# A change to a kernel

A Trainium2 kernel in raw Bass. Each change is traced through the code before it is run; then its result is given, and at the end why.

## The inputs

From the reference program:

~~~python
kernel_name = 'mk_lm_tower_d1_tok_ids2048_r4_bf9a18'
~~~

The reference program's inputs, by name, type and shape:

~~~text
x: int32 [16, 512]
L0_tok_weight: float32 [8000, 64]
L0_attn_gamma: float32 [512]
L0_attn_beta: float32 [512]
L0_attn_W_in: float32 [512, 384]
L0_attn_b_in: float32 [384]
L0_attn_W_out: float32 [128, 512]
L0_attn_b_out: float32 [512]
L0_attn_W_skip: float32 [512, 512]
L0_attn_b_skip: float32 [512]
L0_ffn_w_fc: float32 [2048, 512]
L0_ffn_w_proj: float32 [512, 2048]
~~~

## The kernel

This version passes the check below. Parts that the changes do not touch are left out, as marked.

~~~python
from contextlib import ExitStack
import numpy as np
import concourse.bass as bass
from concourse import mybir
ALU = mybir.AluOpType
ACT = mybir.ActivationFunctionType
AX = mybir.AxisListType.X
F32 = mybir.dt.float32
BF16 = mybir.dt.bfloat16
U32 = mybir.dt.uint32
P = 128
SEQS, TOK, EMB = 16, 512, 64
D = TOK
S = 128
KT = TOK // P
KD = D // P
GATES = 3 * S
HID = 4 * D
PAIRS = SEQS // 2
PHASES = 4
HPP = HID // PHASES
HC = HPP // P
UNITS = PHASES * PAIRS
# ... lines 24 to 26 left out
NB = UW // QB
# ... lines 28 to 30 left out
SHRINKS = [float(np.float32(s)) for s in np.linspace(0.4, 1.0, 16)]
NS = len(SHRINKS)
EPS = 1e-5
ZR = 3
Z_BANK = (0, 1, 6)
SLOTS = NS + 3
SHRINK_SLOTS = ((0, 1), (2, 3), (4, 5), (6, 7, 8), (9, 10), (11, 12, 13), (14, 15), (16, 17, 18))
RING = 3
def build(nc, ids, table, gamma, beta, w_in, b_in, w_out, b_out, w_skip, b_skip, w_fc, w_proj, out):
    ctx = ExitStack()
    with ctx:
# ... lines 42 to 45 left out
        xt_dram = nc.dram_tensor("xt_dram", [SEQS, P, 2 * KD * TOK], BF16).ap()
        acc_dram = nc.dram_tensor("acc_dram", [SEQS, P, KT * D], F32).ap()
        ident = sb("ident", [P, P])
        ones_mean = sb("ones_mean", [P, P])
# ... lines 50 to 55 left out
        shrink_val = sb("shrink_val", [P, NS])
        shrink_rank = sb("shrink_rank", [P, NS])
        idx = sb("idx", [P, SEQS * KT], U32)
        wc = sb("wc", [P, KT, GATES + D])
        w_out_sb = sb("w_out_sb", [P, D])
        gamma_sb = sb("gamma_sb", [P, KD])
        beta_sb = sb("beta_sb", [P, KD])
        b_in_sb = sb("b_in_sb", [P, 3])
        c_in = sb("c_in", [P, 3])
        ones_bf = sb("ones_bf", [P, P], BF16)
        bias3 = sb("bias3", [P, D], BF16)
# ... lines 67 to 69 left out
        emb_t = sb("emb_t", [P, TOK])
        emb_c = sb("emb_c", [P, KT, 2, EMB])
        lhs = sb("lhs", [P, 2, TOK])
        rhs = sb("rhs", [P, 2, D])
        gate_w = sb("gate_w", [P, 2, GATES])
        gate_x = sb("gate_x", [P, TOK])
        cov = sb("cov", [P, 2, EMB])
        quad = sb("quad", [P, KT, 2, EMB])
        scaled = sb("scaled", [P, 2, KT, 2, EMB])
        var1 = sb("var1", [P, KT, 2])
        stat = sb("stat", [P, 8, KT, 2])
        mix = sb("mix", [P, 2, 4, TOK])
        gate_y = sb("gate_y", [P, 2, TOK])
        bn6 = sb("bn6", [P, 2 * KT, 6])
        mean_var = sb("mean_var", [P, 2 * KT, 2])
        table_seen = sb("table_seen", [P, 1])
        stats_seen = sb("stats_seen", [P, 4])
# ... lines 87 to 94 stand in the diff
        w_raw = sb("w_raw", [P, UW])
        w_norm = sb("w_norm", [P, UW])
        q_mag = sb("q_mag", [P, RING, UW])
        q_int = sb("q_int", [P, RING, UW], BF16)
        q_dif = sb("q_dif", [P, RING, UW])
        err = sb("err", [P, NS, NB])
        pick = sb("pick", [P, 2, NS, NB])
        qs = sb("qs", [P, 8, NB])
        w_scaled = sb("w_scaled", [P, UW])
        w_clip = sb("w_clip", [P, UW])
        w_q = sb("w_q", [P, UW])
        g_hi = sb("g_hi", [P, ZR, TOK], BF16)
        g_lo = sb("g_lo", [P, ZR, TOK], BF16)
        mlp_f32 = mix[:].rearrange("p e j t -> p (e j) t")
        relu_z = mlp_f32[:, 0:ZR, :]
        act_g = mlp_f32[:, ZR:2 * ZR, :]
        bias_f32 = mlp_f32[:, 0:4, :]
        bias_bf = xt[:, 0, 0, 0:3, :]
        bank = [ctx.enter_context(nc.psum_tensor(f"bank{i}", [P, 512], F32)) for i in range(8)]
        Q_BANK = R1_BANK = 7
        QUAD_BANK = R12_BANK = 0
        PROJ_BANK, SKIP_BANK = 1, 3
        COV_BANK = SWAP_BANK = 2
# ... lines 118 to 120 left out
        XT_BANK = (6, 4, 5, 0, 6, 4, 5, 6)
        consts_in = sem("consts_in")
        idx_in = sem("idx_in")
        pool_const = sem("pool_const")
        zero_gate = sem("zero_gate")
        bias_part = sem("bias_part")
        bias_done = sem("bias_done")
        cin_ps = sem("cin_ps")
        wg_ready = sem("wg_ready")
        wmean_ps = sem("wmean_ps")
        wc_ready = sem("wc_ready")
        cin_ready = sem("cin_ready")
# ... lines 133 to 159 left out
        xt_ps = sem("xt_ps")
        xf_ready = sem("xf_ready")
        xt_hi = sem("xt_hi")
        xt_lo = sem("xt_lo")
        stored = [sem("stored0"), sem("stored1")]
# ... lines 165 to 184 left out
        x_in = [sem("x_in0"), sem("x_in1")]
        acc_in = [sem("acc_in0"), sem("acc_in1")]
# ... lines 187 to 204 left out
        def w_load(eng, u):
            eng.dma_start(w_next[:, 0:HALF], w_fc[bass.ds(u, 1), :, :].rearrange("a p n -> p (a n)")).then_inc(w_in_sem, 16)
            eng.dma_start(w_next[:, HALF:UW], w_proj[bass.ds(u, 1), :, :].rearrange("a p n -> p (a n)")).then_inc(w_in_sem, 16)
# ... lines 208 to 211 left out
        def act_round(act, u, s):
            if s == 0:
                act.wait_ge(q_norm, u + 1)
            if s >= RING:
                act.wait_ge(q_int_ready, u * (NS - 1) + s - RING + 1)
            act.activation(q_mag[:, s % RING, :], w_norm[:], ACT.Identity, bias=magic[:, 0:1],
                           scale=1.0 / SHRINKS[s]).then_inc(q_rounded, 1)
        def act_square(act, u, s):
            act.wait_ge(q_dif_ready, u * NS + s + 1)
            act.activation(q_dif[:, s % RING, :], q_dif[:, s % RING, :], ACT.Square).then_inc(q_sq_ready, 1)
        def act_shrink(act, u, s):
            if s == 0:
                act_round(act, u, 0)
            if 2 <= s < NS + 2:
                act_square(act, u, s - 2)
            if s + 1 < NS:
                act_round(act, u, s + 1)
        def slot(t, u):
            return t[:, bass.ds(u + 1, 1), :].rearrange("p a n -> p (a n)")
# ... lines 231 to 237 left out
        def dve_norm(dve, u, n=1):
# ... lines 239 to 242 left out
            dve_link(dve, dve.tensor_scalar(qs[:, 1, :], qs[:, 0, :], 1e-8, 1.0 / QMAX, ALU.max, ALU.mult), base, n + 2)
            dve_link(dve, dve.reciprocal(qs[:, 2, :], qs[:, 1, :]), base, n + 3)
            dve.tensor_tensor(blocks(w_norm[:]), blocks(w_norm[:]), per_block(qs[:, 2, :]), ALU.mult).then_inc(q_norm, 1)
        def dve_shrink(dve, u, s):
            if s < NS - 1:
                dve.wait_ge(q_rounded, u * NS + s + 1)
                dve.tensor_scalar(q_int[:, s % RING, :], q_mag[:, s % RING, :], MAGIC + QMAX, MAGIC, ALU.min,
                                  ALU.subtract).then_inc(q_int_ready, 1)
            if 1 <= s < NS + 1:
                r = s - 1
                if r >= RING:
                    dve.wait_ge(err_ready, u * NS + r - RING + 1)
                if r < NS - 1:
                    dve.wait_ge(q_int_ready, u * (NS - 1) + r + 1)
                    dve.scalar_tensor_tensor(out=q_dif[:, r % RING, :], in0=q_int[:, r % RING, :], scalar=SHRINKS[r],
                                             in1=w_norm[:], op0=ALU.mult, op1=ALU.subtract).then_inc(q_dif_ready, 1)
                else:
                    dve.wait_ge(q_rounded, u * NS + r + 1)
                    dve.scalar_tensor_tensor(out=q_dif[:, r % RING, :], in0=q_mag[:, r % RING, :], scalar=MAGIC,
                                             in1=w_norm[:], op0=ALU.subtract, op1=ALU.subtract).then_inc(q_dif_ready, 1)
            if 3 <= s < NS + 3:
                r = s - 3
                dve.wait_ge(q_sq_ready, u * NS + r + 1)
                dve.tensor_reduce(err[:, r, :], blocks(q_dif[:, r % RING, :]), AX, ALU.add).then_inc(err_ready, 1)
        def dve_select(dve, u):
            base = u * QSTEPS
            by_block = err[:].rearrange("p s b -> p b s")
            dve.wait_ge(err_ready, u * NS + NS)
            dve_link(dve, dve.tensor_reduce(qs[:, 3, :], by_block, AX, ALU.min), base, 6)
            least = qs[:, 3, :].unsqueeze(1).to_broadcast([P, NS, NB])
            rank = shrink_rank[:].unsqueeze(2).to_broadcast([P, NS, NB])
            value = shrink_val[:].unsqueeze(2).to_broadcast([P, NS, NB])
            dve_link(dve, dve.tensor_tensor(pick[:, 0, :, :], err[:], least, ALU.is_equal), base, 7)
            dve_link(dve, dve.tensor_tensor(pick[:, 1, :, :], pick[:, 0, :, :], rank, ALU.mult), base, 8)
            dve_link(dve, dve.tensor_reduce(qs[:, 4, :], pick[:, 1, :, :].rearrange("p s b -> p b s"), AX, ALU.max), base, 9)
            first = qs[:, 4, :].unsqueeze(1).to_broadcast([P, NS, NB])
            dve_link(dve, dve.tensor_tensor(pick[:, 0, :, :], pick[:, 1, :, :], first, ALU.is_equal), base, 10)
            dve_link(dve, dve.tensor_tensor(pick[:, 1, :, :], pick[:, 0, :, :], value, ALU.mult), base, 11)
            dve_link(dve, dve.tensor_reduce(qs[:, 5, :], pick[:, 1, :, :].rearrange("p s b -> p b s"), AX, ALU.max), base, 12)
            dve_link(dve, dve.tensor_tensor(qs[:, 6, :], qs[:, 5, :], qs[:, 1, :], ALU.mult), base, 13)
            dve.reciprocal(qs[:, 7, :], qs[:, 6, :]).then_inc(scale_ready, 1)
        def dve_clip(dve, m, n=5):
            dve.wait_ge(w_scaled_ready, m + 1)
            dve_link(dve, dve.tensor_scalar(w_clip[:], w_scaled[:], MAGIC, MAGIC + QMAX, ALU.add, ALU.min), m * QSTEPS, n)
            dve.tensor_scalar(w_scaled[:], w_clip[:], MAGIC - QMAX, MAGIC, ALU.max, ALU.subtract).then_inc(clip_ready, 1)
        def dve_weights(dve, m):
            dve.wait_ge(w_hi_ready, m + 1)
            dve.tensor_tensor(slot(w_lo, m - 1), bank[Q_BANK][:], slot(w_hi, m - 1), ALU.subtract).then_inc(w_lo_ready, 1)
# ... lines 291 to 293 left out
        def pool_dequant(pool, m, base, n):
            pool.wait_ge(clip_ready, m + 1)
            pool_link(pool, pool.tensor_tensor(blocks(w_clip[:]), blocks(w_scaled[:]), per_block(qs[:, 6, :]), ALU.mult), base, n)
            pool_link(pool, pool.tensor_tensor(w_clip[:], w_clip[:], w_raw[:], ALU.subtract), base, n + 1)
            pool.tensor_tensor(w_q[:], w_raw[:], w_clip[:], ALU.add).then_inc(w_q_ready, 1)
        def pool_keep(pool, u):
            pool.wait_ge(w_q_ready, u + 1)
            pool.wait_ge(w_in_sem, u * 32 + 32)
            pool.tensor_tensor(w_raw[:], w_next[:], one[:].to_broadcast([P, UW]), ALU.mult).then_inc(w_kept, 1)
        def pool_scale(pool, u):
            pool.wait_ge(scale_ready, u + 1)
            pool.tensor_tensor(blocks(w_scaled[:]), blocks(w_raw[:]), per_block(qs[:, 7, :]), ALU.mult).then_inc(w_scaled_ready, 1)
        def pe_weights(pe, m):
            pe.wait_ge(w_q_ready, m + 1)
            for k in range(UT):
                last = pe.transpose(bank[Q_BANK][:, k * P:(k + 1) * P], w_q[:, k * P:(k + 1) * P], ident[:])
            last.then_inc(w_t_ps, 1)
        block = ctx.enter_context(nc.Block())
        @block.sync
        def _(sp):
            sp.dma_start(idx[:], ids).then_inc(idx_in, 16)
            w_load(sp, 0)
            w_in_v = w_in.rearrange("(k p) n -> p k n", p=P)
            w_skip_v = w_skip.rearrange("(k p) n -> p k n", p=P)
            sp.dma_start(wc[:, :, 0:GATES], w_in_v).then_inc(consts_in, 16)
            sp.dma_start(wc[:, :, GATES:GATES + D], w_skip_v).then_inc(consts_in, 16)
            sp.dma_start(gamma_sb[:], gamma).then_inc(consts_in, 16)
            sp.dma_start(beta_sb[:], beta).then_inc(consts_in, 16)
            sp.dma_start(b_in_sb[:], b_in).then_inc(consts_in, 16)
# ... lines 323 to 339 stand in the diff
            def load_acc(g, e):
                sp.dma_start(res[:, e].rearrange("p k d -> p (k d)"),
                             acc_dram[bass.ds(g, 1), :, :].rearrange("a p n -> p (a n)")).then_inc(acc_in[e], 16)
            def after_group(n, g, g_next, e, to_out):
                if g_next is not None:
                    sp.wait_ge(z_ps, n * 2 * HC + (e + 1) * HC)
                    load_x(g_next, e)
                sp.wait_ge(o_added, n * 2 * KT + KT * (e + 1) + KT)
                if to_out:
                    sp.dma_start(out[bass.ds(g, 1), :, :].rearrange("a (k p) d -> p (a k) d", p=P),
                                 res[:, e]).then_inc(acc_out[e], 16)
                else:
                    sp.dma_start(acc_dram[bass.ds(g, 1), :, :].rearrange("a p n -> p (a n)"),
                                 res[:, e].rearrange("p k d -> p (k d)")).then_inc(acc_out[e], 16)
# ... lines 354 to 369 stand in the diff
            pool.wait_ge(pool_pro, 1)
            pool.affine_select(out=ident[:], in_=ident[:], compare_op=ALU.not_equal, fill=1.0, base=0,
                               pattern=[[-1, P]], channel_multiplier=1).then_inc(pool_const, 1)
            pool.memset(ones_bf[:], 1.0)
            pool.memset(ones_mean[:], 1.0 / TOK).then_inc(pool_const, 1)
            pool.memset(magic[:], MAGIC).then_inc(pool_const, 1)
            for s in range(NS):
                pool.memset(shrink_val[:, s:s + 1], SHRINKS[s])
                pool.memset(shrink_rank[:, s:s + 1], float(NS - s)).then_inc(pool_const, 1)
            for t in (w_raw, w_q):
                pool.memset(t[:], 0.0)
            pool.memset(w_scaled[:], 0.0).then_inc(w_scaled_ready, 1)
            pool.memset(eps[:], EPS)
            pool.memset(neg_one[:], -1.0)
            pool.memset(one[:], 1.0)
            pool.memset(neg_half[:], -0.5).then_inc(pool_pro, 1)
            pool.wait_ge(pool_pro, 2)
            def gather(p, e):
                if e == 0:
                    pool.tensor_copy(idx_now[:], idx[:, bass.ds(p * 2 * KT, 2 * KT)]).then_inc(idx_ready, 1)
                    pool.wait_ge(idx_ready, p + 1)
                    pool.tensor_tensor(idx_seen[:], neg_one[:, 0:1], neg_one[:, 0:1], ALU.mult)
                for k in range(KT):
                    pool.indirect_dma_start(emb_next[:, k, e, :], None, table,
                                            bass.IndirectOffsetOnAxis(ap=idx_now[:, e * KT + k:e * KT + k + 1], axis=0)
                                            ).then_inc(emb_in, 16)
            def take_embeddings(p):
                pool.wait_ge(emb_in, p * 2 * KT * 16 + 2 * KT * 16)
                pool.tensor_tensor(emb3[:, :, 0:2, :], emb_next[:], one[:].unsqueeze(2).unsqueeze(3).to_broadcast([P, KT, 2, EMB]),
                                   ALU.mult).then_inc(next_copied, 1)
                pool.tensor_tensor(emb3[:, :, 2, :], emb_next[:, :, 0, :], one[:].unsqueeze(2).to_broadcast([P, KT, EMB]),
                                   ALU.mult).then_inc(emb3_ready, 1)
# ... lines 402 to 404 left out
            def rsqrt_pair(base):
                pool_link(pool, pool.tensor_tensor(stat[:, 0], var1[:], eps[:], ALU.add), base, 1)
                pool_link(pool, pool.tensor_tensor(stat[:, 1], stat[:, 0], neg_half[:], ALU.pow), base, 2)
                pool_link(pool, pool.tensor_tensor(stat[:, 2], var1[:], stat[:, 1], ALU.mult), base, 3)
                pool_link(pool, pool.tensor_tensor(stat[:, 3], stat[:, 2], stat[:, 1], ALU.mult), base, 4)
                pool_link(pool, pool.tensor_tensor(stat[:, 4], stat[:, 3], eps[:], ALU.add), base, 5)
                pool_link(pool, pool.tensor_tensor(stat[:, 5], stat[:, 4], neg_half[:], ALU.pow), base, 6)
                pool.tensor_tensor(stat[:, 6], stat[:, 5], stat[:, 1], ALU.mult).then_inc(r12_ready, 1)
            def scale_embeddings(p):
                for which, r in ((1, 1), (0, 6)):
                    if r == 6:
                        pool.wait_ge(r12_ready, p + 1)
                    pool.tensor_tensor(scaled[:, which], emb3[:, :, 0:2, :], stat[:, r].unsqueeze(3).to_broadcast([P, KT, 2, EMB]),
                                       ALU.mult).then_inc(scaled_ready, 1)
            def rsqrt_mlp(i, e, base):
                pool.wait_ge(mv_ready, i * 2 + e + 1)
                mv = mean_var[:, e * KT:(e + 1) * KT, :]
                pool_link(pool, pool.tensor_tensor(stat3[:, e, 0, :], mv[:, :, 1], eps[:, :, 0], ALU.add), base, 1)
                pool_link(pool, pool.tensor_tensor(stat3[:, e, 1, :], stat3[:, e, 0, :], neg_half[:, :, 0], ALU.pow), base, 2)
                pool.tensor_tensor(stat3[:, e, 2, :], mv[:, :, 0], neg_one[:], ALU.mult).then_inc(r3_part, 1)
                pool.wait_ge(r3_part, i * 2 + e + 1)
                pool.tensor_tensor(stat3[:, e, 3, :], stat3[:, e, 2, :], stat3[:, e, 1, :], ALU.mult).then_inc(r3_ready, 1)
            def normalise(i, e):
                pool.wait_ge(r3_ready, 2 * i + e + 1)
                pool.wait_ge(h2_sb, 2 * KT * i + (e + 1) * KT)
                pool.tensor_tensor(stats_seen[:, 2 + e:3 + e], neg_one[:, 0:1], neg_one[:, 0:1], ALU.mult)
                for k in range(KT):
                    last = pool.tensor_scalar(mix[:, e, k, :], res[:, e, k, :], stat3[:, e, 1, k:k + 1], stat3[:, e, 3, k:k + 1],
                                              ALU.mult, ALU.add)
                last.then_inc(x2_ready, 1)
# ... lines 435 to 447 left out
            def mixer_step(i, front, more):
                base = i * POOL_STEPS + FRONT_STEPS
                for e in range(2):
                    pool.wait_ge(scan_done, 2 * i + e + 1)
                    pool.wait_ge(tanh_ready, 2 * i + e + 1)
                    pool.tensor_tensor(gate_y[:, e, :], mix[:, e, 3, :], gate_y[:, e, :], ALU.mult).then_inc(y_ready, 1)
                pool_dequant(pool, i, base, 1)
                pool_keep(pool, i)
                if more:
                    pool.wait_ge(emb3_ready, i + 2)
                    gather(i + 2, 0)
                rsqrt_mlp(i, 0, base + 2)
                normalise(i, 0)
                if front:
                    pool.wait_ge(var1_ready, i + 2)
                    rsqrt_pair(base + 4)
                    scale_embeddings(i + 1)
                rsqrt_mlp(i, 1, base + (10 if front else 4))
# ... lines 466 to 473 stand in the diff
                    pool.wait_ge(scaled_ready, 2 * i + 4)
                    take_embeddings(i + 2)
                pool_scale(pool, i)
            with pool.Fori(0, PAIRS - 2) as i:
                mixer_step(i, True, True)
            mixer_step(PAIRS - 2, True, False)
            mixer_step(PAIRS - 1, False, False)
            def low_part(n, k):
                pool.wait_ge(g_hi_ready, n * 2 * HC + k + 1)
                pool.tensor_tensor(g_lo[:, k % ZR, :], act_g[:, k % ZR, :], g_hi[:, k % ZR, :], ALU.subtract).then_inc(g_lo_ready, 1)
            def mlp_step(n, finish, quant):
                m = n + PAIRS
                if finish:
                    pool_dequant(pool, m, n * TAIL_STEPS + PAIRS * POOL_STEPS, 1)
                low_part(n, 0)
                if quant:
                    pool_keep(pool, m)
                for k in range(1, 2 * HC):
                    low_part(n, k)
                if quant:
                    pool_scale(pool, m)
            for ph in range(PHASES - 1):
                with pool.Fori(0, PAIRS) as i:
                    mlp_step(i + ph * PAIRS, True, True)
            mlp_step((PHASES - 1) * PAIRS, True, False)
            with pool.Fori(1, PAIRS) as i:
                mlp_step(i + (PHASES - 1) * PAIRS, False, False)
        @block.tensor
        def _(pe):
            pe.wait_ge(consts_in, 8 * 16)
            pe.wait_ge(pool_const, 3 + NS)
            for j in range(3):
                for k in range(KD):
# ... lines 507 to 520 stand in the diff
                pe.wait_ge(emb3_ready, p + 1)
                for k in range(KT):
                    last = pe.transpose(bank[Q_BANK][:, k * P:(k + 1) * P], tile(k), ident[:])
                last.then_inc(et_ps, 1)
            def mean(p):
                pe.wait_ge(emb3_ready, p + 1)
                for k in range(KT):
                    last = pe.matmul(bank[COV_BANK][:, 0:P], ones_mean[:], tile(k), start=(k == 0), stop=(k == KT - 1))
                last.then_inc(mean_ps, 1)
            def covariance(p):
                pe.wait_ge(emb_c_ready, p + 1)
                for k in range(KT):
                    both = emb_c[:, k].rearrange("p a b -> p (a b)")
                    last = pe.matmul(bank[COV_BANK][:, P:2 * P], both, both, start=(k == 0), stop=(k == KT - 1))
                last.then_inc(cov_ps, 1)
            def quadratic(p):
                pe.wait_ge(et_sb, p + 1)
                pe.wait_ge(cov_sb, p + 1)
                for k in range(KT):
                    last = pe.matmul(bank[QUAD_BANK][:, k * P:(k + 1) * P], emb_t[:, k * P:(k + 1) * P],
                                     cov[:].rearrange("p a b -> p (a b)"), start=True, stop=True)
                last.then_inc(quad_ps, 1)
            def project():
                for k in range(KT):
                    pe.matmul(bank[PROJ_BANK][:, 0:GATES], tile(k), wc[:, k, 0:GATES], start=(k == 0), stop=(k == KT - 1))
                    last = pe.matmul(bank[SKIP_BANK][:], tile(k), wc[:, k, GATES:GATES + D], start=(k == 0), stop=(k == KT - 1))
                last.then_inc(proj_ps, 1)
                for k in range(KT):
                    last = pe.transpose(bank[SWAP_BANK][:, k * P:(k + 1) * P], tile(k, 1), ident[:])
                last.then_inc(swap_ps, 1)
            def transpose_scaled(p):
                for b, which in ((R1_BANK, 1), (R12_BANK, 0)):
                    pe.wait_ge(scaled_ready, 2 * p + 2 - which)
                    for k in range(KT):
                        last = pe.transpose(bank[b][:, k * P:(k + 1) * P], scaled[:, which, k].rearrange("p a b -> p (a b)"), ident[:])
# ... lines 556 to 564 stand in the diff
                for k in range(KT):
                    m = e * KT + k
                    o = bank[TILE_BANK[m % TR]][:]
                    if m >= TR:
                        pe.wait_ge(h2_sb, 2 * KT * i + m - TR + 1)
                    pe.matmul(o, ones_bf[:], bias3[:], start=True, stop=False)
                    pe.matmul(o, lhs[:, e, k * P:(k + 1) * P], rhs[:, e, :], start=False, stop=False)
                    pe.matmul(o, gate_y[:, e, k * P:(k + 1) * P], w_out_sb[:], start=False, stop=True).then_inc(h2_ps, 1)
            def transpose_x(i, e, front):
                pe.wait_ge(x2_ready, 2 * i + e + 1)
                for d in range(KD):
                    m = e * KD + d
                    if m < TR:
                        pe.wait_ge(h2_sb, 2 * KT * i + 2 * KT - TR + 1 + m)
                    elif m == KD - 1:
                        if front:
                            pe.wait_ge(var1_ready, i + 2)
                    else:
# ... lines 583 to 595 stand in the diff
                    for j in range(3):
                        pe.matmul(bank[GATE_BANK[e][j]][:], gate_w[:, e, j * S:(j + 1) * S], gate_x[:],
                                  start=True, stop=True).then_inc(gates_ps, 1)
                if front:
                    transpose_embeddings(i + 1)
                    covariance(i + 1)
                residual(i, 0)
                if front:
                    pe.wait_ge(y_ready, 2 * i + 2)
                    quadratic(i + 1)
                pe_weights(pe, i)
                residual(i, 1)
                transpose_x(i, 0, front)
                if front:
                    project()
                    pe.wait_ge(w_lo_ready, i + 1)
                    pe.wait_ge(xt_lo, 2 * KD * i + 2 * KD)
                    transpose_scaled(i + 1)
                transpose_x(i, 1, front)
            with pe.Fori(0, PAIRS - 1) as i:
                mixer_step(i, True)
            mixer_step(PAIRS - 1, False)
            def up(n, unit0, e, c):
                if c == 0:
                    pe.wait_ge(x_in[e], n * 16 + 16)
                z = bank[Z_BANK[(e * HC + c) % ZR]][:]
                for d in range(KD):
                    at, t = unit0 + 1 + 2 * c + d // 2, d % 2
                    hi, lo = w_hi[:, at, t * P:(t + 1) * P], w_lo[:, at, t * P:(t + 1) * P]
                    pe.matmul(z, hi, xt[:, e, 0, d, :], start=(d == 0), stop=False)
                    pe.matmul(z, hi, xt[:, e, 1, d, :], start=False, stop=False)
                    last = pe.matmul(z, lo, xt[:, e, 0, d, :], start=False, stop=(d == KD - 1))
                last.then_inc(z_ps, 1)
            def down(n, unit0, e, c):
# ... lines 630 to 640 left out
                for k in range(KT):
                    o = bank[2 + k][:].rearrange("p (a b) -> p a b", b=HALF)
                    last = pe.matmul(o, g_lo[:, j % ZR, k * P:(k + 1) * P], w_h, start=False, stop=(c == HC - 1))
                    if c == HC - 1:
                        last.then_inc(o_ps, 1)
            def mlp_step(ph, n, finish):
                def ups(*js):
                    for j in js:
                        up(n, ph * PAIRS, *divmod(j, HC))
                def downs(*js):
                    for j in js:
                        down(n, ph * PAIRS, *divmod(j, HC))
                ups(0, 1, 2)
                downs(0)
                if finish:
                    pe_weights(pe, n + PAIRS)
                downs(1)
                if finish:
                    pe.wait_ge(w_lo_ready, n + PAIRS + 1)
                ups(3, 4)
                for j in range(5, 2 * HC):
# ... lines 662 to 667 stand in the diff
                    with pe.Fori(0, PAIRS) as i:
                        mlp_step(ph, i + ph * PAIRS, True)
                else:
                    mlp_step(ph, ph * PAIRS, True)
                    with pe.Fori(1, PAIRS) as i:
                        mlp_step(ph, i + ph * PAIRS, False)
        @block.scalar
        def _(act):
# ... lines 676 to 682 stand in the diff
            def take_et(p):
                act.wait_ge(et_ps, p + 1)
                act.activation(emb_t[:], bank[Q_BANK][:], ACT.Copy).then_inc(et_sb, 1)
            def own(e):
                return slice(e * EMB, (e + 1) * EMB)
            def take_cov(p):
                act.wait_ge(cov_ps, p + 1)
                for e in range(2):
                    last = act.activation(cov[own(e), e, :], bank[COV_BANK][own(e), P + e * EMB:P + (e + 1) * EMB], ACT.Copy,
                                          scale=1.0 / (EMB * D))
                last.then_inc(cov_sb, 1)
            def take_projections(p):
                act.wait_ge(proj_ps, p + 1)
                for e in range(2):
                    act.activation(gate_w[own(e), e, :], bank[PROJ_BANK][own(e), 0:GATES], ACT.Copy, scale=0.125)
                    act.activation(rhs[own(e), e, :], bank[SKIP_BANK][own(e), :], ACT.Copy, scale=0.125)
            def take_swapped(p):
                act.wait_ge(swap_ps, p + 1)
                for e in range(2):
                    act.activation(lhs[own(1 - e), e, :], bank[SWAP_BANK][own(1 - e), :], ACT.Copy)
                    last = act.activation(rhs[own(1 - e), e, :], bank[SWAP_BANK][own(1 - e), :], ACT.Copy, scale=0.125)
                last.then_inc(front_ready, 1)
            def take_scaled(p):
                act.wait_ge(scaled_ps, 2 * p + 1)
                for e in range(2):
                    act.activation(lhs[own(e), e, :], bank[R1_BANK][own(e), :], ACT.Copy)
                act.wait_ge(scaled_ps, 2 * p + 2)
                act.activation(gate_x[:], bank[R12_BANK][:], ACT.Copy)
            def take_residual(i, m):
                e, k = divmod(m, KT)
                if k == 0:
                    act.wait_ge(stage_free[e], i + 1)
                act.wait_ge(h2_ps, 2 * KT * i + m + 1)
                act.activation(res[:, e, k, :], bank[TILE_BANK[m % TR]][:], ACT.Copy).then_inc(h2_sb, 1)
            def high_parts(i, e, slices):
                for d in slices:
# ... lines 719 to 725 stand in the diff
            take_projections(0)
            take_scaled(0)
            take_swapped(0)
            def mixer_step(i, front):
                act.activation(table_seen[:], magic[:], ACT.Sigmoid)
                act_shrink(act, i, 0)
                act_shrink(act, i, 1)
                for e in range(2):
                    b0, _, b2 = GATE_BANK[e]
                    act.wait_ge(gates_ps, 6 * i + 3 * e + 3)
                    act.activation(mix[:, e, 0, :], bank[b0][:], ACT.Sigmoid, bias=c_in[:, 0:1]).then_inc(alpha_ready, 1)
                    if e == 0:
                        act.wait_ge(xt_lo, 2 * KD * i + KD)
                    act.activation(gate_y[:, e, :], bank[b2][:], ACT.Tanh, bias=c_in[:, 2:3]).then_inc(tanh_ready, 1)
                    if front and e == 0:
                        take_et(i + 1)
                    act_shrink(act, i, 2 + e)
# ... lines 743 to 760 left out
                high_parts(i, 0, range(KD))
# ... lines 762 to 775 left out
                for s in range(16, SLOTS):
                    act_shrink(act, i, s)
            with act.Fori(0, PAIRS - 1) as i:
# ... lines 779 to 794 left out
            for ph in range(PHASES - 1):
                if ph < PHASES - 2:
                    with act.Fori(0, PAIRS) as i:
                        mlp_step(i + ph * PAIRS, True, True, True)
                else:
                    with act.Fori(0, PAIRS - 1) as i:
                        mlp_step(i + ph * PAIRS, True, True, True)
                    mlp_step(ph * PAIRS + PAIRS - 1, True, True, False)
            mlp_step((PHASES - 1) * PAIRS, True, False, False)
            with act.Fori(1, PAIRS) as i:
                mlp_step(i + (PHASES - 1) * PAIRS, False, False, False)
        @block.vector
        def _(dve):
            dve.memset(qs[:], 0.0)
            for e in range(2):
                dve.memset(gate_w[(1 - e) * EMB:(2 - e) * EMB, e, :], 0.0)
                dve.memset(cov[(1 - e) * EMB:(2 - e) * EMB, e, :], 0.0)
# ... lines 812 to 817 stand in the diff
                bias_step[0] += 1
                dve.wait_ge(bias_part, bias_step[0])
            bias_link(dve.tensor_tensor(bias_f32[:, 2, :], bias_f32[:, 0, :], bias_f32[:, 1, :], ALU.add))
            bias_link(dve.tensor_copy(bias_bf[:, 0, :], bias_f32[:, 2, :]))
            bias_link(dve.tensor_tensor(bias_f32[:, 3, :], bias_f32[:, 2, :], bias_bf[:, 0, :], ALU.subtract))
            bias_link(dve.tensor_copy(bias_bf[:, 1, :], bias_f32[:, 3, :]))
            bias_link(dve.tensor_tensor(bias_bf[:, 2, :], bias_f32[:, 3, :], bias_bf[:, 1, :], ALU.subtract))
            for part in range(3):
# ... lines 826 to 843 stand in the diff
                dve.wait_ge(mean_ps, p + 1)
                mean = bank[COV_BANK][:, 0:P].rearrange("p (a b) -> p a b", b=EMB).unsqueeze(1).to_broadcast([P, KT, 2, EMB])
                dve.tensor_tensor(emb_c[:], emb3[:, :, 0:2, :], mean, ALU.subtract).then_inc(emb_c_ready, 1)
            def variance(p):
                dve.wait_ge(quad_ps, p + 1)
                dve.tensor_tensor(quad[:], bank[QUAD_BANK][:].rearrange("p (k a b) -> p k a b", a=2, b=EMB), emb3[:, :, 0:2, :],
                                  ALU.mult).then_inc(quad_done, 1)
                dve.wait_ge(quad_done, p + 1)
                dve.tensor_reduce(var1[:], quad[:], AX, ALU.add).then_inc(var1_ready, 1)
            def statistics(i, m):
                dve.wait_ge(h2_sb, 2 * KT * i + m + 1)
                dve.bn_stats(bn6[:, m, :], res[:, m // KT, m % KT, :]).then_inc(bn_done, 1)
            def aggregate(i, e):
                dve.wait_ge(bn_done, 2 * KT * i + (e + 1) * KT)
                dve.tensor_scalar(stats_seen[:, e:e + 1], magic[:], 1.0, None, ALU.mult)
# ... lines 859 to 877 stand in the diff
                    alpha, keep, drive, state = (mix[:, e, j, :] for j in range(4))
                    dve.wait_ge(alpha_ready, 2 * i + e + 1)
                    dve.tensor_scalar(keep, alpha, -1.0, 1.0, ALU.mult, ALU.add)
                    dve.scalar_tensor_tensor(out=drive, in0=bank[b1][:], scalar=c_in[:, 1:2], in1=alpha, op0=ALU.add,
                                             op1=ALU.mult).then_inc(drive_done, 1)
                    dve.wait_ge(drive_done, 2 * i + e + 1)
                    dve.tensor_tensor_scan(state, keep, drive, 0.0, ALU.mult, ALU.add).then_inc(scan_done, 1)
                    dve_shrink(dve, i, 2 + e)
                for m in range(KT):
                    statistics(i, m)
                    if m < KT - 1:
                        dve_shrink(dve, i, 4 + m)
                aggregate(i, 0)
                if front:
                    variance(i + 1)
                dve_weights(dve, i)
                for m in range(KT, 2 * KT):
                    statistics(i, m)
# ... lines 896 to 905 stand in the diff
                mixer_step(i, True)
            mixer_step(PAIRS - 1, False)
            def add_group(n, e):
                dve.wait_ge(acc_in[e], n * 16 + 16)
                for k in range(KT):
                    dve.wait_ge(o_ps, n * 2 * KT + e * KT + k + 1)
                    dve.tensor_tensor(res[:, e, k, :], bank[2 + k][:], res[:, e, k, :], ALU.add).then_inc(o_added, 1)
            def mlp_step(n, finish, quant):
                m = n + PAIRS
                if finish:
                    dve_clip(dve, m, 1)
                if quant:
                    dve_norm(dve, m, 2)
                for k in range(2 * HC):
                    if k == HC + 1:
                        add_group(n, 0)
                    dve.wait_ge(g_ready, n * 2 * HC + k + 1)
                    dve.tensor_scalar(g_hi[:, k % ZR, :], act_g[:, k % ZR, :], 1.0, None, ALU.mult).then_inc(g_hi_ready, 1)
# ... lines 924 to 931 left out
            for ph in range(PHASES - 1):
                with dve.Fori(0, PAIRS) as i:
                    mlp_step(i + ph * PAIRS, True, True)
            mlp_step((PHASES - 1) * PAIRS, True, False)
            with dve.Fori(1, PAIRS) as i:
                mlp_step(i + (PHASES - 1) * PAIRS, False, False)
def kernel(x, L0_tok_weight, L0_attn_gamma, L0_attn_beta, L0_attn_W_in, L0_attn_b_in, L0_attn_W_out, L0_attn_b_out,
# ... lines 939 to 942 left out
    halves = D // HALF
    arrays = {
        "ids": arr(x).reshape(SEQS * KT, P).T,
        "table": arr(L0_tok_weight),
        "gamma": arr(L0_attn_gamma).reshape(KD, P).T,
        "beta": arr(L0_attn_beta).reshape(KD, P).T,
# ... lines 949 to 954 left out
        "w_fc": arr(L0_ffn_w_fc).reshape(PHASES, HC, P, halves, HALF).transpose(0, 1, 3, 2, 4).reshape(UNITS, P, HALF),
        "w_proj": arr(L0_ffn_w_proj).reshape(halves, KD // halves, P, PHASES, HC, P).transpose(3, 4, 0, 2, 1, 5)
# ... lines 957 to 962 left out
    out = nc.dram_tensor("out", (SEQS, TOK, D), F32, kind="ExternalOutput").ap()
# ... lines 964 to 967 left out
~~~

## The check

Each version is built for the chip and then run in the instruction-level simulator with its race detector on. The run must end, and the outputs must be finite and agree with the reference within bounds. A version can fail by a data race, a semaphore race, a deadlock, NaN or inf, wrong values, a read of memory that it has not written, or a refusal by the build. The simulator fills memory that was never written with NaN and refuses most reads of bytes that still belong to an earlier tile.

## Change 1, to the kernel above

~~~diff
--- before.py
+++ after.py
@@ -87,8 +87,8 @@
         stat3 = sb("stat3", [P, 2, 4, KT])
         res = sb("res", [P, 2, KT, D])
         xt = sb("xt", [P, 2, 2, KD, TOK], BF16)
-        x_f32 = (gate_y[:, 0, :], gate_y[:, 1, :], quad[:].rearrange("p a b c -> p (a b c)"),
-                 emb_c[:].rearrange("p a b c -> p (a b c)"))
+        x_f32 = (gate_y[:, 0, :], gate_y[:, 1, :])
+        PS = len(x_f32)
         w_hi = sb("w_hi", [P, UNITS + 1, UW], BF16)
         w_lo = sb("w_lo", [P, UNITS + 1, UW], BF16)
         w_next = sb("w_next", [P, UW])
@@ -323,17 +323,25 @@
             sp.dma_start(w_out_sb[:], w_out).then_inc(consts_in, 16)
             sp.dma_start(bias_f32[:, 0, :], b_out.partition_broadcast(P)).then_inc(consts_in, 16)
             sp.dma_start(bias_f32[:, 1, :], b_skip.partition_broadcast(P)).then_inc(consts_in, 16)
-            with sp.Fori(0, PAIRS) as i:
-                for e in range(2):
-                    sp.wait_ge(xt_hi, i * 2 * KD + (e + 1) * KD + KD)
-                    sp.wait_ge(xt_lo, i * 2 * KD + (e + 1) * KD + KD)
-                    sp.dma_start(xt_dram[bass.ds(i * 2 + e, 1), :, :].rearrange("a p n -> p (a n)"),
-                                 xt[:, e].rearrange("p a k t -> p (a k t)")).then_inc(stored[e], 16)
+            def store_x(i, e):
+                sp.wait_ge(xt_hi, i * 2 * KD + (e + 1) * KD + KD)
+                sp.wait_ge(xt_lo, i * 2 * KD + (e + 1) * KD + KD)
+                sp.dma_start(xt_dram[bass.ds(i * 2 + e, 1), :, :].rearrange("a p n -> p (a n)"),
+                             xt[:, e].rearrange("p a k t -> p (a k t)")).then_inc(stored[e], 16)
+            with sp.Fori(0, PAIRS - 1) as i:
+                for e in range(2):
+                    store_x(i, e)
                     sp.dma_start(acc_dram[bass.ds(i * 2 + e, 1), :, :].rearrange("a p n -> p (a n)"),
                                  res[:, e].rearrange("p k d -> p (k d)")).then_inc(stored[e], 16)
                 for e in range(2):
                     sp.wait_ge(stored[e], i * 32 + 32)
                     sp.nop().then_inc(stage_free[e], 1)
+            for e in range(2):
+                store_x(PAIRS - 1, e)
+                sp.nop().then_inc(x_in[e], 16)
+                sp.nop().then_inc(acc_in[e], 16)
+            for e in range(2):
+                sp.wait_ge(stored[e], (PAIRS - 1) * 32 + 16)
             def load_x(g, e):
                 sp.dma_start(xt[:, e].rearrange("p a k t -> p (a k t)"),
                              xt_dram[bass.ds(g, 1), :, :].rearrange("a p n -> p (a n)")).then_inc(x_in[e], 16)
@@ -354,16 +362,15 @@
                 sp.wait_ge(acc_out[e], n * 16 + 16)
                 if g_next is not None:
                     load_acc(g_next, e)
-            for e in range(2):
-                load_x(e, e)
-                load_acc(e, e)
             for ph in range(PHASES):
                 last_phase = ph == PHASES - 1
-                with sp.Fori(0, PAIRS - 1) as i:
+                for e in range(2):
+                    after_group(ph * PAIRS, SEQS - 2 + e, e, e, last_phase)
+                with sp.Fori(1, PAIRS - 1) as i:
                     for e in range(2):
-                        after_group(i + ph * PAIRS, i * 2 + e, i * 2 + 2 + e, e, last_phase)
-                for e in range(2):
-                    after_group(ph * PAIRS + PAIRS - 1, SEQS - 2 + e, e if ph < PHASES - 1 else None, e, last_phase)
+                        after_group(i + ph * PAIRS, i * 2 - 2 + e, i * 2 + e, e, last_phase)
+                for e in range(2):
+                    after_group(ph * PAIRS + PAIRS - 1, SEQS - 4 + e, None if last_phase else SEQS - 2 + e, e, last_phase)
         @block.gpsimd
         def _(pool):
             pool.memset(ident[:], 0.0).then_inc(pool_pro, 1)
@@ -466,8 +473,8 @@
                 normalise(i, 1)
                 if more:
                     gather(i + 2, 1)
-                for d in range(KD):
-                    pool.wait_ge(xf_ready, KD * i + d + 1 + KD)
+                for d in range(PS):
+                    pool.wait_ge(xf_ready, PS * i + d + 1)
                     pool.tensor_tensor(xt[:, 1, 1, d, :], x_f32[d], xt[:, 1, 0, d, :], ALU.subtract).then_inc(xt_lo, 1)
                 if more:
                     pool.wait_ge(swap_ps, i + 2)
@@ -507,14 +514,11 @@
                     last = pe.matmul(bank[0][:, j:j + 1], wc[:, k, j * S:(j + 1) * S], beta_sb[:, k:k + 1],
                                      start=(k == 0), stop=(k == KD - 1))
             last.then_inc(cin_ps, 1)
-            pe.wait_ge(wg_ready, 1)
-            for k in range(KD):
-                pe.matmul(bank[1][:, 0:GATES], ones_mean[:], wc[:, k, 0:GATES], start=(k == 0), stop=(k == KD - 1))
-            for k in range(KD):
-                last = pe.matmul(bank[2][:], ones_mean[:], wc[:, k, GATES:GATES + D], start=(k == 0), stop=(k == KD - 1))
-            last.then_inc(wmean_ps, 1)
-            pe.wait_ge(wc_ready, 1)
-            pe.wait_ge(bias_done, 2)
+            def weight_means(b, first, last_column):
+                for k in range(KD):
+                    last = pe.matmul(bank[b][:, 0:last_column - first], ones_mean[:], wc[:, k, first:last_column],
+                                     start=(k == 0), stop=(k == KD - 1))
+                last.then_inc(wmean_ps, 1)
             def tile(k, at=0):
                 return emb3[:, k, at:at + 2, :].rearrange("p a b -> p (a b)")
             def transpose_embeddings(p):
@@ -556,9 +560,15 @@
                     last.then_inc(scaled_ps, 1)
             transpose_embeddings(0)
             mean(0)
+            pe.wait_ge(wg_ready, 1)
+            weight_means(PROJ_BANK, 0, GATES)
             covariance(0)
+            weight_means(SKIP_BANK, GATES, GATES + D)
+            pe.wait_ge(cin_ready, 1)
             quadratic(0)
+            pe.wait_ge(wc_ready, 1)
             project()
+            pe.wait_ge(bias_done, 2)
             transpose_scaled(0)
             def residual(i, e):
                 pe.wait_ge(y_ready, 2 * i + e + 1)
@@ -583,13 +593,13 @@
                         if m < 2 * KD - 1:
                             pe.wait_ge(xt_lo, 2 * KD * i + KD + m - KD + 1)
                         else:
-                            pe.wait_ge(xf_ready, KD * i + KD + 1)
+                            pe.wait_ge(xf_ready, PS * i + 1)
                     for k in range(KT):
                         last = pe.transpose(bank[XT_BANK[m]][:, k * P:(k + 1) * P], mix[:, e, k, d * P:(d + 1) * P], ident[:])
                     last.then_inc(xt_ps, 1)
             def mixer_step(i, front):
                 pe.wait_ge(front_ready, i + 1)
-                pe.wait_ge(xf_ready, KD * i + KD)
+                pe.wait_ge(xt_lo, 2 * KD * i + KD)
                 if front:
                     mean(i + 1)
                 for e in range(2):
@@ -662,6 +672,7 @@
                     downs(j - ZR)
                     ups(j)
                 downs(5, 6, 7)
+            pe.wait_ge(xt_lo, 2 * KD * PAIRS + KD)
             for ph in range(PHASES):
                 pe.wait_ge(w_lo_ready, (ph + 1) * PAIRS)
                 if ph < PHASES - 1:
@@ -676,7 +687,6 @@
             for e in range(2):
                 act.nop().then_inc(stage_free[e], 1)
             act.nop().then_inc(xt_hi, KD)
-            act.nop().then_inc(xf_ready, KD)
             act.wait_ge(pool_const, 3 + NS)
             act.wait_ge(cin_ready, 1)
             act.wait_ge(zero_gate, 1)
@@ -719,7 +729,7 @@
                     m = e * KD + d
                     act.wait_ge(xt_ps, 2 * KD * i + m + 1)
                     act.activation(xt[:, e, 0, d, :], bank[XT_BANK[m]][:], ACT.Copy).then_inc(xt_hi, 1)
-                    if e == 1:
+                    if e == 1 and d < PS:
                         act.activation(x_f32[d], bank[XT_BANK[m]][:], ACT.Copy).then_inc(xf_ready, 1)
             take_et(0)
             take_cov(0)
@@ -812,6 +822,11 @@
             dve.memset(bias3[:], 0.0).then_inc(zero_gate, 1)
             dve.wait_ge(zero_gate, 1)
             dve.wait_ge(consts_in, 8 * 16)
+            dve.wait_ge(cin_ps, 1)
+            dve.tensor_tensor(c_in[:], bank[0][:, 0:3], b_in_sb[:], ALU.add).then_inc(cin_ready, 1)
+            for k in range(KD):
+                last = dve.tensor_scalar(wc[:, k, 0:GATES], wc[:, k, 0:GATES], gamma_sb[:, k:k + 1], None, ALU.mult)
+            last.then_inc(wg_ready, 1)
             bias_step = [0]
             def bias_link(ins):
                 ins.then_inc(bias_part, 1)
@@ -826,18 +841,6 @@
                 row = 32 * part
                 last = dve.tensor_copy(bias3[row:row + 1, :], bias_bf[row:row + 1, part, :])
             last.then_inc(bias_done, 2)
-            dve.wait_ge(cin_ps, 1)
-            dve.tensor_tensor(c_in[:], bank[0][:, 0:3], b_in_sb[:], ALU.add).then_inc(cin_ready, 1)
-            for k in range(KD):
-                last = dve.tensor_scalar(wc[:, k, 0:GATES], wc[:, k, 0:GATES], gamma_sb[:, k:k + 1], None, ALU.mult)
-            last.then_inc(wg_ready, 1)
-            dve.wait_ge(wg_ready, 1)
-            dve.wait_ge(wmean_ps, 1)
-            for k in range(KD):
-                dve.tensor_tensor(wc[:, k, 0:GATES], wc[:, k, 0:GATES], bank[1][:, 0:GATES], ALU.subtract)
-                last = dve.tensor_tensor(wc[:, k, GATES:GATES + D], wc[:, k, GATES:GATES + D], bank[2][:], ALU.subtract)
-            last.then_inc(wc_ready, 1)
-            dve.wait_ge(pool_const, 3 + NS)
             dve.nop().then_inc(o_added, KT)
             dve.nop().then_inc(xt_lo, KD)
             def centre(p):
@@ -859,19 +862,28 @@
                 for k in range(KT):
                     last = dve.bn_aggr(mean_var[:, e * KT + k, :], bn6[:, e * KT + k, :])
                 last.then_inc(mv_ready, 1)
-            def low_parts(i):
-                for d in range(KD):
-                    dve.wait_ge(xt_hi, 2 * KD * i + d + 1 + KD)
-                    dve.tensor_tensor(xt[:, 0, 1, d, :], bank[XT_BANK[d]][:], xt[:, 0, 0, d, :], ALU.subtract).then_inc(xt_lo, 1)
+            def low_parts(i, e, slices):
+                for d in slices:
+                    m = e * KD + d
+                    dve.wait_ge(xt_hi, 2 * KD * i + m + 1 + KD)
+                    dve.tensor_tensor(xt[:, e, 1, d, :], bank[XT_BANK[m]][:], xt[:, e, 0, d, :], ALU.subtract).then_inc(xt_lo, 1)
             centre(0)
+            dve.wait_ge(wg_ready, 1)
+            dve.wait_ge(wmean_ps, 1)
+            for k in range(KD):
+                dve.tensor_tensor(wc[:, k, 0:GATES], wc[:, k, 0:GATES], bank[PROJ_BANK][:, 0:GATES], ALU.subtract)
+            dve.wait_ge(wmean_ps, 2)
+            for k in range(KD):
+                last = dve.tensor_tensor(wc[:, k, GATES:GATES + D], wc[:, k, GATES:GATES + D], bank[SKIP_BANK][:], ALU.subtract)
+            last.then_inc(wc_ready, 1)
             variance(0)
+            dve.wait_ge(pool_const, 3 + NS)
             def mixer_step(i, front):
                 dve_norm(dve, i)
                 dve_clip(dve, i)
                 dve_shrink(dve, i, 0)
                 dve_shrink(dve, i, 1)
                 if front:
-                    dve.wait_ge(xt_lo, 2 * KD * i + KD)
                     centre(i + 1)
                 for e in range(2):
                     b1 = GATE_BANK[e][1]
@@ -896,10 +908,11 @@
                     if m < 2 * KT - 1:
                         dve_shrink(dve, i, 3 + m)
                 aggregate(i, 1)
-                low_parts(i)
-                for s in range(10, 14):
+                low_parts(i, 0, range(KD))
+                for s in range(10, 15):
                     dve_shrink(dve, i, s)
-                for s in range(14, SLOTS):
+                low_parts(i, 1, range(PS, KD))
+                for s in range(15, SLOTS):
                     dve_shrink(dve, i, s)
                 dve_select(dve, i)
             with dve.Fori(0, PAIRS - 1) as i:
~~~

### Trace

1. Hunks in order.
 - `x_f32` shrinks to the two `gate_y` slices; `PS` = 2.
 - SP: mixer stores peeled to 7 trips plus a tail that increments `x_in`/`acc_in` by `nop`; MLP group order becomes 14, 15, 0, 1, …, 13.
 - Pool: low parts of e=1 only for d = 0, 1.
 - PE: weight means move to banks 1 and 3, spread through the front prologue; `wg_ready`, `wc_ready`, `bias_done` waits move and a `cin_ready` wait is new; `xf_ready` counts change; new `xt_lo` waits at step start and before the MLP.
 - ACT: the `xf_ready` preload goes; `x_f32` copies only for d < 2.
 - DVE: prologue reordered, one `xt_lo` wait removed, low parts of e=1 d=2,3 added after shrink slot 14.

2. Counts on `xt_lo`. The preload `dve.nop().then_inc(xt_lo, KD)` gives 4. Each step adds 4 (DVE, e=0), 2 (Pool) and 2 (DVE, e=1), so 8. After step 0 it is 12, after step 3 it is 36, after step 7 it is 68. `store_x(i,1)` waits 8i+12: 12, 36, 68. The MLP wait is 2*4*8+4 = 68. All equal the complete total.

3. Can mixed Pool and DVE increments meet a partial wait early? The partial waits are PE's 8i+5..8i+7, with `front` also its 8i+8, and `store_x(i,0)`'s 8i+8. DVE does `low_parts(i, 0, range(KD))` before its e=1 parts. With `front`, PE waits `2 * KD * i + 2 * KD` before `transpose_x(i, 1, front)`, and Pool's increments need `xf_ready` from those later transposes, so the first four are DVE's. In step 7 that wait is absent; PE's m=4 needs only 61, and whether ACT's e=1 copies come after all four DVE parts depends on lines 762 to 775, which are left out. Pool's first low part follows the same chain there as in the old code; the change adds no earlier increment.

4. Can step i+1 increments stand in for a late Pool increment of step i? ACT waits `xt_lo` 8i+4 before its first Tanh, hence before any later `xt_hi`, and DVE's parts wait on `xt_hi`. The substitute cannot exist.

5. `xf_ready`: ACT now adds 2 per step from 0. Pool waits 2i+d+1: 1, 2 first; 15, 16 last. PE's m=7 waits 2i+1, the second read of bank 6 (m=4) by ACT. Removing the preload matches removing `+ KD`.

6. PSUM for the new DVE reads. m=6 is bank 5, m=7 is bank 6. DVE waits `xt_hi` 8i+m+5, after ACT's only read of them, since d ≥ `PS` has no second copy. The next PE writer must wait: `pe.wait_ge(xt_lo, 2 * KD * i + KD)` opens each step and 68 opens the MLP. ACT's second read of bank 4 (m=5) precedes `xf_ready`, then Pool's increment, so it is covered as well.

7. Does the new DVE wait deadlock? It sits after slot 14. ACT before slot 16 needs at most `q_dif_ready` for square 13, produced by DVE slot 14. Round 15 needs `q_int_ready` for 12, from DVE slot 12. DVE slot 14 needs round 14 and square 11, both from ACT slot 13; if ACT places e=1 copies earlier, those depend on PE and the first low parts only. Since the visible tail from 16 follows, the e=1 copies lie within the omitted lines, and either placement progresses. PE's m=7 waits `xf_ready` from ACT's d=0 copy, which comes first.

8. Removed `dve.wait_ge(xt_lo, …)` before `centre(i + 1)`. It guarded `emb_c` while it held `x_f32[3]`; that alias is gone. The older reader, PE's `covariance(i)`, precedes `mean(i + 1)` on PE, and `centre` waits `mean_ps`. The Trainium skill states matmuls complete in program order. `quad` is now DVE-only.

9. `gate_y` reuse: ACT overwrites it after transposes that follow `residual(i, 1)` on PE. The next Tanh waits `xt_lo` 8i+4, after Pool's reads. `xt` writes by DVE for e=1 come after `xt_hi`, hence after ACT's `stage_free[1]`, so the earlier store has finished.

10. Prologue, DVE: `cin_ps`, `c_in`, scaling, bias, `centre(0)`, then `wg_ready` and `wmean_ps` 1. PE: `mean(0)` before any of these, then `wg_ready`, bank 1 means, `covariance(0)` needing `centre(0)`, bank 3 means, `cin_ready`, `quadratic(0)`. No cycle on the printed lines. Bank 0 is rewritten after `cin_ready`, following DVE's read. Banks 1 and 3 are rewritten by `project()` after `wc_ready`, which the last DVE subtraction signals. Widths are 384 and 512 fp32, each within a bank.

11. Moved `bias_done`: first consumer of `bias3` is `residual`, later. `bias_f32` and `bias_bf` alias `mix` and `xt`; ACT first overwrites them behind `gates_ps` and `xt_ps`, both after PE's wait. The `pool_const` wait on DVE still precedes the shrink and magic constants used in the mixer; `centre`, the subtractions and `variance` use none.

12. SP tail. `stored[e]` is 7*32 = 224 after the loop, then 240; the wait is 7*32+16 = 240. `stage_free` gets 1+7 = 8, and ACT's last wait is 8. The `nop` increments sit after the `xt_hi`/`xt_lo` waits, so `xt[:, e]` is complete. Could `res` change while being stored? Pair 7 is no longer stored by the mixer, and Pool's `normalise` lies upstream of `xt_lo`. The store of `xt` overlaps only PE reads until the 240 wait precedes any `load_x`.

13. MLP order: n=0 uses g=14+e in place and loads 0+e; i=1 uses 0+e and loads 2+e; i=6 uses 10+e and loads 12+e; n=7 uses 12+e and loads 14+e unless last. `x_in` is 16 from the nop, then 16 per load, matching n*16+16. `acc_dram` 14 and 15, unwritten by the mixer, are written at n=0 before the n=7 load, separated by `acc_out`. In the last phase all 16 groups go to `out` once. Printed weight indices use n and unit, never g.

14. MLP may begin sooner. `relu_z` and `act_g` alias `mix`, whose transposes precede `z_ps`. Banks 0, 2 to 6 are clear by 68, and bank 7 by `w_lo_ready` 8. `front_ready` 8 covers bank 1's projection reads, and 68 covers DVE's later read there of step 7's gates.

15. No fault is found. The riskiest new access is DVE's read of banks 5 and 6 for e=1; it is closed by the `xt_hi` wait ahead and the full-count `xt_lo` waits on PE. The remaining doubt is ACT's omitted interleave. The forecast is a pass.

Verdict before the run: it passes the check (chance of passing: 82 in 100).

### Result

The version passed the check.

## Why change 1 passed

A near version failed with a data race:

~~~text
PsumBankConflict: PSUM bank conflict (core 0): PE WRITE(bank6) and the earlier Activation READ(bank6) both use PSUM bank 6, partitions 0-31, and nothing orders them: the earlier instruction is Activation instruction #573 and engine PE is only synchronized with Activation instructions through #567.
Prior Instruction I-3128 : ACT Activation wait:S[xt_ps]>=64 out=[dt.bfloat16@xt_set+5632:[[8192, 128], [1, 512]]] in=[dt.float32@bank6_set:[[512, 128], [1, 512]], 0, 1, 0] func=ActivationFunctionType.Copy  update:S[xt_hi]++1
[cut]
~~~

From that version to this one:

~~~diff
--- before.py
+++ after.py
@@ -673,4 +673,5 @@
                     ups(j)
                 downs(5, 6, 7)
+            pe.wait_ge(xt_lo, 2 * KD * PAIRS + KD)
             for ph in range(PHASES):
                 pe.wait_ge(w_lo_ready, (ph + 1) * PAIRS)
~~~

The weakest point is the start of the MLP, where PE reuses PSUM banks that mixer step 7 still reads. `ups(0, 1, 2)` writes `Z_BANK = (0, 1, 6)`, and the only wait inside `up` is `pe.wait_ge(x_in[e], n * 16 + 16)` for e=0. The phase's `w_lo_ready` wait of 8 is met by `dve_weights` of step 7, which DVE runs before its low parts, so it does not cover them either.

SP's nop raises `x_in[0]` right after `store_x(PAIRS - 1, 0)`, whose waits are `xt_hi` 64 and `xt_lo` 64, and before `store_x(PAIRS - 1, 1)`. Those waits do not cover slice m=7, which ACT copies from bank 6.

The near version lacks `pe.wait_ge(xt_lo, 2 * KD * PAIRS + KD)`. Its message names an ACT read of bank 6 waiting `xt_ps` >= 64, which is 8*7+7+1, so m=7. PE is synchronized with ACT only through #567, while the read is #573. The PE write is likely the j=2 `up`.

With the line, PE waits for 68 = 4 + 8*8, every `xt_lo` increment. The last DVE part waits `xt_hi` 68, after that ACT copy, so both engines' bank reads are finished.

In the earlier kernel, `load_x` ran after SP had waited for both halves, so `x_in[0]` implied m=7 as well.

The deciding rule, that the two accesses to one bank need an order, comes from the message. The Trainium skill's PSUM page likewise says two engines must not use one bank and quadrant at once.

The trace in hindsight. The forecast was right. Step 6 decided it: it takes the DVE reads of banks 5 and 6, follows them to the next PE writer, and names the 68 wait before the MLP; steps 2 and 14 recount 68 and apply it to Z banks 0 and 6, with `front_ready` covering bank 1's projection reads. The trace did not say that `x_in[0]` alone would leave m=7 open, which the near version's run shows.



Steps 3 and 7 leaned on the left-out ACT lines. The pass settles both doubts for the simulator: no semaphore race from mixed Pool and DVE increments of `xt_lo` in step 7, and no deadlock from the new DVE wait after slot 14. Behaviour on a chip is not run.

To carry over. When a DMA-backed ready signal is replaced by an earlier per-half nop, list which other halves' PSUM reads the old signal also implied, and check that the next PE writer of those banks waits for a count that implies those reads.
